# Graph layer combining gated attention and graph convolution on normalised features

A Trainium2 kernel in raw Bass, and a series of changes to it. Each change is traced through the code, then its result is given.

The kernel normalises 2048 rows of 256 features in nine units of tiles, applies a ReLU, and splits operands into float16 high and low parts so that two or three matmuls stand for one finer product. One instruction stream per engine is written in its own block: `sync` and `gpsimd` start the loads and stores, `scalar` and `vector` prepare operands and read PSUM, and `tensor` does transposes and matmuls. The first phase projects each tile (`wide`), forms attention scores and starts the adjacency product. The second phase builds masked exponentials in rings of slots and accumulates attention and convolution per pair of output tiles, then gates, squashes and adds the input. Counting semaphores order every hand-over between engines, including the reuse of PSUM banks and ring slots.

## The inputs

The reference program's inputs, by name, type and shape:

~~~text
x: float32 [2048, 256]
adj: float32 [2048, 2048]
L0_gnn_W_sa: float32 [256, 256]
L0_gnn_a_sa: float32 [1, 512]
L0_gnn_W_gcnb: float32 [256, 256]
L0_gnn_b_gcnb: float32 [256]
L0_gnn_Wa: float32 [1, 512]
L0_gnn_ba: float32 [1]
L0_gnn_Wb: float32 [1, 512]
L0_gnn_bb: float32 [1]
~~~

## The kernel

This version passes the check below.

~~~python
from contextlib import ExitStack
import math
import concourse.bass as bass
from concourse import mybir
F32 = mybir.dt.float32
F16 = mybir.dt.float16
ALU = mybir.AluOpType
ACT = mybir.ActivationFunctionType
P = 128
N = 2048
D = 256
NT = N // P
KT = D // P
GT = 4
NG = NT // GT
CW = 512
NC = N // CW
NPAIR = NT // 2
JP = NT // 2
NE = NC * JP
ZRING = 3
LAG = 2
ESLOT = 12
ADJ = 3
AGG = 3
BANK = 512
H_SCALE = 2.0 ** 8
W_SCALE = 2.0 ** 5
PROD = H_SCALE * W_SCALE
MV_SCALE = 2.0 ** 4
E_SCALE = 2.0 ** 15
FAR = 60000.0
LN_EPS = 1e-5
SUM_EPS = 1e-5
SLOPE = 0.01
CA, CB, SL, SR = range(4)
NX = 4
WA = D + NX
WG = D + 2
C_AVEC, C_WT = 0, 4
C_END = C_WT + KT * D
R_BAB, R_BIAS = 0, 2
R_END = R_BIAS + D
WARM = 7
UNITS = ((0, 1), (1, 2), (2, 4), (4, 6), (6, 8), (8, 10), (10, 12), (12, 14), (14, 16))
NU = len(UNITS)
SL_PARTS = ((0, 4), (4, 16))
SL_UNIT = 4
SL_BANKS = (2, 0)
SL_COLS = slice(BANK - P, BANK)
X_PARTS = ((0, 1), (1, 2), (2, 4), (4, 6), (6, 8), (8, 12), (12, 16))
WIDE_BANKS = (6, 2)
B_BANKS = (4, 6, 4, 4)
ADJ_PIECES = ((0, 0, 2), (0, 2, 4), (0, 4, 8), (0, 8, 12), (0, 12, 16), (1, 0, 8), (1, 8, 16), (2, 0, 8), (2, 8, 16), (3, 0, 8), (3, 8, 16))
def x_part(u):
    return next(i for i, (lo, hi) in enumerate(X_PARTS) if lo <= UNITS[u][0] < hi)
def piece_of(c, j):
    return next(i for i, (pc, lo, hi) in enumerate(ADJ_PIECES) if pc == c and lo <= j < hi)
def build(nc, x, adj_t, w_wide, w_post, consts, rows, sl_line, out):
    with ExitStack() as ctx:
        def sb(name, shape, dt):
            return ctx.enter_context(nc.sbuf_tensor(name, shape, dt))
        def sem(name):
            return ctx.enter_context(nc.semaphore(name))
        ps = ctx.enter_context(nc.psum_tensor("ps", [P, 8, BANK], F32))
        wa_sb = sb("wa_sb", [P, KT, WG], F32)
        wg_sb = sb("wg_sb", [P, KT, WG], F32)
        c_sb = sb("c_sb", [P, C_END], F32)
        r_sb = sb("r_sb", [P, R_END], F32)
        wa_hi = sb("wa_hi", [P, KT, WA], F16)
        wa_lo = sb("wa_lo", [P, KT, WA], F16)
        wg_hi = sb("wg_hi", [P, KT, WG], F16)
        wg_lo = sb("wg_lo", [P, KT, WG], F16)
        ident = sb("ident", [P, P], F32)
        table = sb("table", [P, 1], F32)
        log_e = sb("log_e", [P, 1], F32)
        log_s = sb("log_s", [P, 1], F32)
        power = sb("power", [P, 2], F32)
        x_sb = sb("x_sb", [P, NT, D], F32)
        stats = sb("stats", [P, NT, 6], F32)
        mean_var = sb("mean_var", [P, NT, 2], F32)
        var_s = sb("var_s", [P, NT], F32)
        neg_mean = sb("neg_mean", [P, NT], F32)
        rstd = sb("rstd", [P, NT], F32)
        shift = sb("shift", [P, NT], F32)
        nat_hi = sb("nat_hi", [P, NT, D], F16)
        nat_lo = sb("nat_lo", [P, NT, D], F16)
        mv_hi = sb("mv_hi", [P, NT, D + 2], F16)
        mv_lo = sb("mv_lo", [P, NT, D + 2], F16)
        exs = sb("exs", [P, NT, NX], F32)
        factor_l = sb("factor_l", [P, NT], F32)
        scale_a = sb("scale_a", [P, NT], F32)
        column = sb("column", [P, NT], F32)
        eps_col = sb("eps_col", [P, NT], F32)
        gate_c = sb("gate_c", [P, NT, 2], F32)
        sl_row = sb("sl_row", [P, N], F32)
        adj16 = sb("adj16", [P, ADJ, NT, CW], F16)
        e_hi = sb("e_hi", [P, 2 * ESLOT, CW], F16)
        e_lo = sb("e_lo", [P, 2 * ESLOT, CW], F16)
        h0t_hi = e_hi[:, 16:24, :].rearrange("p (k s) n -> p k (s n)", k=KT)
        h0t_lo = e_lo[:, 16:24, :].rearrange("p (k s) n -> p k (s n)", k=KT)
        zeros = e_hi[:, 0, :]
        z = sb("z", [P, ZRING, 2, CW], F32)
        far = sb("far", [P, 2, 2, CW], F16)
        agg_hi = sb("agg_hi", [P, AGG, KT, CW], F16)
        agg_lo = sb("agg_lo", [P, AGG, KT, CW], F16)
        gate_in = sb("gate_in", [P, 2, 2, 2], F32)
        gate_t = sb("gate_t", [P, 2, 2, 2], F32)
        gate_b = sb("gate_b", [P, 2, 2], F32)
        den = sb("den", [P, 2, 2], F32)
        rden = sb("rden", [P, 2, 2], F32)
        weight_a = sb("weight_a", [P, 2, 2], F32)
        part_b = sb("part_b", [P, 2, D], F32)
        sl_turn = [part_b[0:hi - lo, h, 0:P] for h, (lo, hi) in enumerate(SL_PARTS)]
        gated_b = sb("gated_b", [P, 2, 2, D], F32)
        logit = sb("logit", [P, 2, 2, D], F32)
        res = sb("res", [P, 2, 2, D], F32)
        x_landed = [sem(f"x_landed{i}") for i in range(len(X_PARTS))]
        x_back = [sem(f"x_back{g}") for g in range(NG)]
        wa_landed = sem("wa_landed")
        wg_landed = sem("wg_landed")
        rows_landed = sem("rows_landed")
        adj_landed = [sem(f"adj_landed{i}") for i in range(len(ADJ_PIECES))]
        res_free = [sem(f"res_free{s}") for s in range(2)]
        ident_ready = sem("ident_ready")
        consts_ready = sem("consts_ready")
        c_landed = sem("c_landed")
        wl_product = sem("wl_product")
        zeros_ready = sem("zeros_ready")
        wa_high = sem("wa_high")
        wl_high = sem("wl_high")
        wa_low = sem("wa_low")
        wa_ready = sem("wa_ready")
        wg_high = sem("wg_high")
        wg_ready = sem("wg_ready")
        stats_done = sem("stats_done")
        moments_done = sem("moments_done")
        var_ready = sem("var_ready")
        rstd_ready = sem("rstd_ready")
        norm_ready = sem("norm_ready")
        h0_done = sem("h0_done")
        nat_high = sem("nat_high")
        nat_ready = sem("nat_ready")
        turned = sem("turned")
        h0t_high = sem("h0t_high")
        h0t_ready = sem("h0t_ready")
        wide_product = sem("wide_product")
        exs_ready = sem("exs_ready")
        factors_done = sem("factors_done")
        scales_ready = sem("scales_ready")
        mv_high = sem("mv_high")
        mv_ready = sem("mv_ready")
        column_done = sem("column_done")
        column_high = sem("column_high")
        narrow_ready = sem("narrow_ready")
        sl_turned = sem("sl_turned")
        sl_moved = sem("sl_moved")
        sl_stored = [sem(f"sl_stored{h}") for h in range(2)]
        sl_ready = [sem(f"sl_ready{h}") for h in range(2)]
        xh_ready = sem("xh_ready")
        b_done = sem("b_done")
        agg_high = sem("agg_high")
        agg_ready = sem("agg_ready")
        far_ready = sem("far_ready")
        z_done = sem("z_done")
        exp_done = sem("exp_done")
        e_high = sem("e_high")
        e_ready = sem("e_ready")
        e_used = sem("e_used")
        post_product = sem("post_product")
        gate_arg = sem("gate_arg")
        b_read = sem("b_read")
        gate_tanh = sem("gate_tanh")
        gate_b_done = sem("gate_b_done")
        b_gated = sem("b_gated")
        a_done = sem("a_done")
        den_done = sem("den_done")
        rden_done = sem("rden_done")
        weight_done = sem("weight_done")
        a_read = sem("a_read")
        tanh_done = sem("tanh_done")
        res_ready = sem("res_ready")
        wt_sb = c_sb[:, C_WT:C_END].rearrange("p (k d) -> p k d", k=KT)
        wl_bank = ps[:, 7, 0:2 * KT].rearrange("p (k n) -> p k n", k=KT)
        last_halves = (slice(D // 2, D), slice(0, D // 2))
        last_banks = (3, 1)
        def turn_bank(u):
            n = (UNITS[u][1] - UNITS[u][0]) * P
            return ps[:, u % 2, 0:KT * n].rearrange("p (k n) -> p k n", k=KT)
        def h0t_cols(tile, u):
            return tile[:, :, UNITS[u][0] * P:UNITS[u][1] * P]
        def wide_bank(t):
            return WIDE_BANKS[t // 2 % 2] + t % 2
        block = ctx.enter_context(nc.Block())
        @block.sync
        def _(sp):
            def load_x(i):
                lo, hi = X_PARTS[i]
                sp.dma_start(x_sb[:, lo:hi, :], x[:, lo:hi, :]).then_inc(x_landed[i], 16)
            load_x(0)
            load_x(1)
            load_x(2)
            sp.dma_start(wa_sb[:, :, :], w_wide).then_inc(wa_landed, 16)
            sp.dma_start(c_sb[:, :], consts).then_inc(c_landed, 16)
            load_x(3)
            sp.wait_ge(x_landed[2], 16)
            load_x(4)
            sp.wait_ge(x_landed[3], 16)
            load_x(5)
            sp.wait_ge(x_landed[4], 16)
            load_x(6)
            sp.wait_ge(x_landed[6], 16)
            sp.dma_start(wg_sb[:, :, :], w_post).then_inc(wg_landed, 16)
            sp.dma_start(r_sb[:, :], rows).then_inc(rows_landed, 16)
            def sl_store(h):
                lo, hi = SL_PARTS[h]
                sp.wait_ge(sl_moved, h + 1)
                sp.dma_start(sl_line[lo * P:hi * P].rearrange("(t i) -> t i", i=P), sl_turn[h]).then_inc(sl_stored[h], 16)
            def sl_spread(h):
                sp.wait_ge(sl_stored[h], 16)
                part = slice(SL_PARTS[h][0] * P, SL_PARTS[h][1] * P)
                sp.dma_start(sl_row[:, part], sl_line[part].partition_broadcast(P)).then_inc(sl_ready[h], 16)
            sl_store(0)
            sl_spread(0)
            sl_store(1)
            sp.wait_ge(turned, NU)
            sp.wait_ge(nat_ready, NPAIR)
            for g in range(NG):
                ts = slice(g * GT, (g + 1) * GT)
                sp.dma_start(x_sb[:, ts, :], x[:, ts, :]).then_inc(x_back[g], 16)
            sl_spread(1)
            for p in range(NPAIR - 1):
                sp.wait_ge(res_ready, p + 1)
                sp.dma_start(out[:, 2 * p:2 * p + 2, :], res[:, p % 2, :, :]).then_inc(res_free[p % 2], 16)
            sp.wait_ge(res_ready, NPAIR)
            sp.dma_start(out[:, NT - 2, :], res[:, 1, 0, :]).then_inc(res_free[1], 16)
            for k, cols in enumerate(last_halves):
                sp.wait_ge(res_ready, NPAIR + 1 + k)
                sp.dma_start(out[:, NT - 1, cols], res[:, 1, 1, cols]).then_inc(res_free[1], 16)
            sp.wait_ge(res_free[0], 16 * (NPAIR // 2))
            sp.wait_ge(res_free[1], 16 * (NPAIR // 2 + 2))
        @block.gpsimd
        def _(pool):
            def load_adj(i):
                c, lo, hi = ADJ_PIECES[i]
                pool.dma_start(adj16[:, c % ADJ, lo:hi, :], adj_t[c, :, lo:hi, :]).then_inc(adj_landed[i], 16)
            def norms(u):
                ts = slice(*UNITS[u])
                pool.wait_ge(var_ready, u + 1)
                pool.tensor_tensor(rstd[:, ts], var_s[:, ts], power[:, 0:UNITS[u][1] - UNITS[u][0]], ALU.pow).then_inc(rstd_ready, 1)
                pool.wait_ge(rstd_ready, u + 1)
                pool.tensor_tensor(shift[:, ts], neg_mean[:, ts], rstd[:, ts], ALU.mult).then_inc(norm_ready, 1)
            pool.memset(power[:, :], -0.5).then_inc(ident_ready, 1)
            pool.memset(ident[:, :], 0.0).then_inc(ident_ready, 1)
            pool.wait_ge(ident_ready, 2)
            pool.affine_select(out=ident[:, :], in_=ident[:, :], compare_op=ALU.not_equal, fill=1.0,
                               base=0, pattern=[[-1, P]], channel_multiplier=1).then_inc(ident_ready, 1)
            pool.wait_ge(x_landed[0], 16)
            load_adj(0)
            norms(0)
            norms(1)
            load_adj(1)
            norms(2)
            load_adj(2)
            norms(3)
            load_adj(3)
            norms(4)
            load_adj(4)
            norms(5)
            norms(6)
            load_adj(5)
            norms(7)
            norms(8)
            load_adj(6)
            load_adj(7)
            load_adj(8)
            pool.wait_ge(scales_ready, NPAIR)
            pool.tensor_scalar(column[:, :], scale_a[:, :], PROD, None, ALU.mult).then_inc(column_done, 1)
            pool.wait_ge(column_done, 1)
            pool.tensor_copy(mv_hi[:, :, D], column[:, :]).then_inc(column_high, 1)
            pool.wait_ge(column_high, 1)
            pool.tensor_tensor(mv_lo[:, :, D], column[:, :], mv_hi[:, :, D], ALU.subtract).then_inc(narrow_ready, 1)
            pool.wait_ge(factors_done, 1)
            pool.tensor_scalar(eps_col[:, :], factor_l[:, :], SUM_EPS * E_SCALE * MV_SCALE, None, ALU.mult)
            pool.wait_ge(rows_landed, 16)
            for m in range(2):
                ins = pool.tensor_scalar(gate_c[:, :, m], exs[:, :, CA + m], r_sb[:, R_BAB + m:R_BAB + m + 1], None, ALU.add)
            ins.then_inc(narrow_ready, 1)
            pool.wait_ge(b_done, 1)
            pool.wait_ge(far_ready, JP)
            load_adj(9)
            load_adj(10)
        @block.scalar
        def _(act):
            def h0_tiles(u):
                act.wait_ge(norm_ready, u + 1)
                for t in range(*UNITS[u]):
                    act.activation(x_sb[:, t, :], x_sb[:, t, :], ACT.Relu, bias=shift[:, t:t + 1],
                                   scale=rstd[:, t:t + 1]).then_inc(h0_done, 1)
            def h0t_highs(u):
                act.wait_ge(turned, u + 1)
                act.activation(h0t_cols(h0t_hi, u), turn_bank(u), ACT.Copy).then_inc(h0t_high, 1)
            def nat_highs(p):
                ts = slice(2 * p, 2 * p + 2)
                act.wait_ge(h0_done, 2 * p + 2)
                act.activation(nat_hi[:, ts, :], x_sb[:, ts, :], ACT.Copy).then_inc(nat_high, 1)
            def mv_highs(p):
                act.wait_ge(exs_ready, p + 1)
                if p == SL_UNIT - 1:
                    sl_lines(0)
                act.activation(scale_a[:, 2 * p:2 * p + 2], exs[:, 2 * p:2 * p + 2, SR], ACT.Exp, bias=log_s[:, 0:1],
                               scale=-SLOPE).then_inc(scales_ready, 1)
                act.wait_ge(scales_ready, p + 1)
                for t in range(2 * p, 2 * p + 2):
                    act.activation(mv_hi[:, t, 0:D], ps[:, wide_bank(t), 0:D], ACT.Copy,
                                   scale=scale_a[:, t:t + 1]).then_inc(mv_high, 1)
            def sl_lines(h):
                act.wait_ge(sl_turned, h + 1)
                act.activation(sl_turn[h], ps[0:SL_PARTS[h][1] - SL_PARTS[h][0], SL_BANKS[h], SL_COLS], ACT.Copy).then_inc(sl_moved, 1)
            def agg_highs(c):
                act.wait_ge(b_done, c + 1)
                if c >= AGG:
                    act.wait_ge(post_product, 2 * (c - AGG) + 2)
                bank = B_BANKS[c]
                act.activation(agg_hi[:, c % AGG, :, :], ps[:, bank:bank + 2, :], ACT.Copy, scale=1.0 / H_SCALE)\
                    .then_inc(agg_high, 1)
            def act_exp(n):
                act.wait_ge(z_done, n + 1)
                act.activation(z[:, n % ZRING, :, :], z[:, n % ZRING, :, :], ACT.Exp, bias=log_e[:, 0:1],
                               scale=SLOPE - 1.0).then_inc(exp_done, 1)
            def act_high(n):
                if n >= ESLOT:
                    act.wait_ge(e_used, n - ESLOT + 1)
                elif n == 8:
                    act.wait_ge(wide_product, NT)
                act.wait_ge(exp_done, n + 1)
                s = 2 * (n % ESLOT)
                act.activation(e_hi[:, s:s + 2, :], z[:, n % ZRING, :, :], ACT.Copy).then_inc(e_high, 1)
            def half_added(g):
                xs = x_sb[:, g * GT:(g + 1) * GT, :]
                act.wait_ge(x_back[g], 16)
                act.activation(xs, xs, ACT.Copy, bias=0.5).then_inc(xh_ready, 1)
            def gates(p):
                act.wait_ge(gate_arg, p + 1)
                if p >= 2:
                    act.wait_ge(weight_done, p - 1)
                act.activation(gate_t[:, p % 2, :, :], gate_in[:, p % 2, :, :], ACT.Tanh, scale=0.5).then_inc(gate_tanh, 1)
            def gated(p):
                act.wait_ge(b_read, p + 1)
                act.wait_ge(gate_b_done, p + 1)
                if p >= 2:
                    act.wait_ge(a_read, p - 1)
                for q in range(2):
                    ins = act.activation(gated_b[:, p % 2, q, :], part_b[:, q, :], ACT.Copy, scale=gate_b[:, p % 2, q:q + 1])
                ins.then_inc(b_gated, 1)
            def squashed(p, n, q=slice(0, 2), cols=slice(0, D)):
                act.wait_ge(a_read, n + 1)
                act.activation(logit[:, p % 2, q, cols], logit[:, p % 2, q, cols], ACT.Tanh, scale=0.25).then_inc(tanh_done, 1)
            act.wait_ge(consts_ready, 1)
            act.activation(table[:, :], log_e[:, :], ACT.Exp)
            h0_tiles(0)
            h0_tiles(1)
            h0t_highs(0)
            h0t_highs(1)
            h0_tiles(2)
            nat_highs(0)
            nat_highs(1)
            h0t_highs(2)
            h0_tiles(3)
            mv_highs(0)
            nat_highs(2)
            for p in range(1, NPAIR):
                if p + 1 < NPAIR:
                    h0t_highs(p + 2)
                if p + 2 < NPAIR:
                    h0_tiles(p + 3)
                    nat_highs(p + 2)
                mv_highs(p)
            act.activation(factor_l[:, :], exs[:, :, SL], ACT.Exp, scale=SLOPE).then_inc(factors_done, 1)
            agg_highs(0)
            sl_lines(1)
            act.wait_ge(wg_landed, 16)
            act.activation(wg_hi[:, :, :], wg_sb[:, :, :], ACT.Copy, scale=W_SCALE).then_inc(wg_high, 1)
            for n in range(NE):
                act_exp(n)
                if n >= 1:
                    act_high(n - 1)
                if n in (2, 3, 4):
                    half_added(n - 2)
                if n == 6:
                    agg_highs(1)
                    half_added(3)
                if n == 10:
                    agg_highs(2)
                    gates(0)
                if n == 11:
                    gated(0)
                if n == 13:
                    gates(1)
                if n == 14:
                    gated(1)
                    squashed(0, 0)
                if n == 16:
                    squashed(1, 1)
                if n == 19:
                    agg_highs(3)
                for p in range(2, 6):
                    if n == 4 * p + 10:
                        gates(p)
                    if n == 4 * p + 11:
                        gated(p)
                    if n == 4 * p + 14 and n < NE:
                        squashed(p, p)
            act_high(NE - 1)
            for p in range(2, 6):
                if 4 * p + 10 >= NE:
                    gates(p)
                if 4 * p + 11 >= NE:
                    gated(p)
                if 4 * p + 14 >= NE:
                    squashed(p, p)
            gates(6)
            gated(6)
            squashed(6, 6)
            gates(7)
            gated(7)
            squashed(7, 7, slice(0, 1))
            for k, cols in enumerate(last_halves):
                squashed(7, 8 + k, slice(1, 2), cols)
        @block.vector
        def _(dve):
            dve.memset(zeros, 0.0).then_inc(zeros_ready, 1)
            dve.memset(log_e[:, :], math.log(E_SCALE))
            dve.memset(log_s[:, :], math.log(MV_SCALE / PROD)).then_inc(consts_ready, 1)
            def moments(u):
                lo, hi = UNITS[u]
                dve.wait_ge(x_landed[x_part(u)], 16)
                for t in range(lo, hi):
                    dve.bn_stats(stats[:, t, :], x_sb[:, t, :]).then_inc(stats_done, 1)
                for t in range(lo, hi):
                    dve.wait_ge(stats_done, t + 1)
                    dve.bn_aggr(mean_var[:, t, :], stats[:, t, :]).then_inc(moments_done, 1)
                dve.wait_ge(moments_done, hi)
                dve.tensor_scalar(neg_mean[:, lo:hi], mean_var[:, lo:hi, 0], -1.0, None, ALU.mult)
                dve.tensor_scalar(var_s[:, lo:hi], mean_var[:, lo:hi, 1], LN_EPS, H_SCALE ** -2, ALU.add, ALU.mult)\
                    .then_inc(var_ready, 1)
            def w_wide():
                dve.wait_ge(wa_landed, 16)
                dve.tensor_scalar(wa_hi[:, :, 0:WG], wa_sb[:, :, :], W_SCALE, None, ALU.mult).then_inc(wa_high, 1)
                dve.wait_ge(wa_high, 1)
                dve.scalar_tensor_tensor(out=wa_lo[:, :, 0:WG], in0=wa_sb[:, :, :], scalar=W_SCALE, in1=wa_hi[:, :, 0:WG],
                                         op0=ALU.mult, op1=ALU.subtract).then_inc(wa_low, 1)
            def w_scores():
                dve.wait_ge(wl_product, 1)
                dve.tensor_scalar(wa_hi[:, :, WG:WA], wl_bank, W_SCALE, None, ALU.mult).then_inc(wl_high, 1)
                dve.wait_ge(wl_high, 1)
                dve.scalar_tensor_tensor(out=wa_lo[:, :, WG:WA], in0=wl_bank, scalar=W_SCALE, in1=wa_hi[:, :, WG:WA],
                                         op0=ALU.mult, op1=ALU.subtract).then_inc(wa_ready, 1)
            def w_post_low():
                dve.wait_ge(wg_high, 1)
                dve.scalar_tensor_tensor(out=wg_lo[:, :, :], in0=wg_sb[:, :, :], scalar=W_SCALE, in1=wg_hi[:, :, :],
                                         op0=ALU.mult, op1=ALU.subtract).then_inc(wg_ready, 1)
            def h0t_lows(u):
                dve.wait_ge(h0t_high, u + 1)
                dve.tensor_tensor(h0t_cols(h0t_lo, u), turn_bank(u), h0t_cols(h0t_hi, u), ALU.subtract).then_inc(h0t_ready, 1)
            def nat_lows(p):
                ts = slice(2 * p, 2 * p + 2)
                dve.wait_ge(nat_high, p + 1)
                dve.tensor_tensor(nat_lo[:, ts, :], x_sb[:, ts, :], nat_hi[:, ts, :], ALU.subtract).then_inc(nat_ready, 1)
            def narrow_results(p):
                bank = wide_bank(2 * p)
                dve.wait_ge(wide_product, 2 * p + 2)
                dve.tensor_scalar(exs[:, 2 * p:2 * p + 2, :], ps[:, bank:bank + 2, D:D + NX], 1.0 / PROD, None, ALU.mult)\
                    .then_inc(exs_ready, 1)
            def mv_lows(p):
                for t in range(2 * p, 2 * p + 2):
                    dve.wait_ge(mv_high, t + 1)
                    dve.scalar_tensor_tensor(out=mv_lo[:, t, 0:D], in0=ps[:, wide_bank(t), 0:D],
                                             scalar=scale_a[:, t:t + 1], in1=mv_hi[:, t, 0:D],
                                             op0=ALU.mult, op1=ALU.subtract).then_inc(mv_ready, 1)
            def agg_lows(c):
                dve.wait_ge(agg_high, c + 1)
                bank = B_BANKS[c]
                dve.scalar_tensor_tensor(out=agg_lo[:, c % AGG, :, :], in0=ps[:, bank:bank + 2, :], scalar=1.0 / H_SCALE,
                                         in1=agg_hi[:, c % AGG, :, :], op0=ALU.mult, op1=ALU.subtract).then_inc(agg_ready, 1)
            def dve_far(n):
                c, j = n // JP, 2 * (n % JP)
                dve.wait_ge(adj_landed[piece_of(c, j)], 16)
                if n >= 2:
                    dve.wait_ge(z_done, n - 1)
                dve.tensor_scalar(far[:, n % 2, :, :], adj16[:, c % ADJ, j:j + 2, :], -FAR, FAR, ALU.mult, ALU.add)\
                    .then_inc(far_ready, 1)
            def dve_z(n):
                c, j = n // JP, 2 * (n % JP)
                if j == 0:
                    dve.wait_ge(sl_ready[min(c, 1)], 16)
                if n >= ZRING:
                    dve.wait_ge(e_ready, n - ZRING + 1)
                dve.wait_ge(far_ready, n + 1)
                for u in range(2):
                    ins = dve.scalar_tensor_tensor(out=z[:, n % ZRING, u, :], in0=sl_row[:, c * CW:(c + 1) * CW],
                                                   scalar=exs[:, j + u, SR:SR + 1], in1=far[:, n % 2, u, :],
                                                   op0=ALU.add, op1=ALU.max)
                ins.then_inc(z_done, 1)
            def dve_low(n):
                dve.wait_ge(e_high, n + 1)
                s = 2 * (n % ESLOT)
                dve.tensor_tensor(e_lo[:, s:s + 2, :], z[:, n % ZRING, :, :], e_hi[:, s:s + 2, :], ALU.subtract)\
                    .then_inc(e_ready, 1)
            def b_parts(p):
                dve.wait_ge(post_product, p + 1)
                if p == 0:
                    dve.wait_ge(narrow_ready, 2)
                if p >= 2:
                    dve.wait_ge(gate_tanh, p - 1)
                dve.scalar_tensor_tensor(out=gate_in[:, p % 2, :, :], in0=ps[:, 6:8, D:D + 2], scalar=1.0 / W_SCALE,
                                         in1=gate_c[:, 2 * p:2 * p + 2, :], op0=ALU.mult, op1=ALU.add).then_inc(gate_arg, 1)
                if p >= 1:
                    dve.wait_ge(b_gated, p)
                bias = r_sb[:, R_BIAS:R_BIAS + D].rearrange("p (o d) -> p o d", o=1).broadcast_to([P, 2, D])
                dve.scalar_tensor_tensor(out=part_b[:, :, :], in0=ps[:, 6:8, 0:D], scalar=1.0 / W_SCALE, in1=bias,
                                         op0=ALU.mult, op1=ALU.add).then_inc(b_read, 1)
            def b_gates(p):
                dve.wait_ge(gate_tanh, p + 1)
                if p >= 2:
                    dve.wait_ge(b_gated, p - 1)
                dve.tensor_scalar(gate_b[:, p % 2, :], gate_t[:, p % 2, :, 1], 1.0, None, ALU.add).then_inc(gate_b_done, 1)
            def a_weights(p, n, done, q=slice(0, 2)):
                s = p % 2
                ts = slice(2 * p + q.start, 2 * p + q.stop)
                banks = slice(2 * s + q.start, 2 * s + q.stop)
                dve.wait_ge(a_done, done)
                dve.tensor_tensor(den[:, s, q], ps[:, banks, D], eps_col[:, ts], ALU.add).then_inc(den_done, 1)
                dve.wait_ge(den_done, n + 1)
                dve.reciprocal(rden[:, s, q], den[:, s, q]).then_inc(rden_done, 1)
                dve.wait_ge(rden_done, n + 1)
                dve.scalar_tensor_tensor(out=weight_a[:, s, q], in0=gate_t[:, s, q, 0], scalar=1.0, in1=rden[:, s, q],
                                         op0=ALU.add, op1=ALU.mult).then_inc(weight_done, 1)
            def logits(p, n, q=range(2)):
                s = p % 2
                dve.wait_ge(weight_done, n + 1)
                dve.wait_ge(b_gated, p + 1)
                if p >= 2:
                    dve.wait_ge(res_ready, p - 1)
                for qq in q:
                    ins = dve.scalar_tensor_tensor(out=logit[:, s, qq, :], in0=ps[:, 2 * s + qq, 0:D],
                                                   scalar=weight_a[:, s, qq:qq + 1], in1=gated_b[:, s, qq, :],
                                                   op0=ALU.mult, op1=ALU.add)
                ins.then_inc(a_read, 1)
            def results(p, n, q=slice(0, 2), cols=slice(0, D)):
                s = p % 2
                dve.wait_ge(tanh_done, n + 1)
                if p >= 2:
                    dve.wait_ge(res_free[s], 16 * (p // 2))
                if p == 0:
                    dve.wait_ge(xh_ready, NG)
                ts = slice(2 * p + q.start, 2 * p + q.stop)
                dve.scalar_tensor_tensor(out=res[:, s, q, cols], in0=logit[:, s, q, cols], scalar=0.5, in1=x_sb[:, ts, cols],
                                         op0=ALU.mult, op1=ALU.add).then_inc(res_ready, 1)
            def a_side(p):
                a_weights(p, p, p + 1)
                logits(p, p)
            moments(0)
            moments(1)
            moments(2)
            w_wide()
            h0t_lows(0)
            w_scores()
            h0t_lows(1)
            moments(3)
            nat_lows(0)
            narrow_results(0)
            nat_lows(1)
            h0t_lows(2)
            moments(4)
            mv_lows(0)
            for p in range(1, NPAIR):
                if p + 1 < NPAIR:
                    nat_lows(p + 1)
                if p > 1:
                    mv_lows(p - 1)
                if p + 4 < NU:
                    moments(p + 4)
                narrow_results(p)
                if p + 1 < NPAIR:
                    h0t_lows(p + 2)
            mv_lows(NPAIR - 1)
            agg_lows(0)
            w_post_low()
            dve_far(0)
            for n in range(NE):
                if n + 1 < NE:
                    dve_far(n + 1)
                dve_z(n)
                if n >= LAG:
                    dve_low(n - LAG)
                if n == 7:
                    agg_lows(1)
                if n == 10:
                    b_parts(0)
                    agg_lows(2)
                if n == 11:
                    b_gates(0)
                if n == 13:
                    a_side(0)
                    b_parts(1)
                if n == 14:
                    b_gates(1)
                if n == 15:
                    results(0, 0)
                    a_side(1)
                if n == 17:
                    results(1, 1)
                if n == 20:
                    agg_lows(3)
                for p in range(2, 6):
                    if n == 4 * p + 10:
                        b_parts(p)
                    if n == 4 * p + 11:
                        b_gates(p)
                    if n == 4 * p + 13:
                        a_side(p)
                    if n == 4 * p + 15:
                        results(p, p)
            for n in range(NE - LAG, NE):
                dve_low(n)
            for p in range(2, 6):
                if 4 * p + 10 >= NE:
                    b_parts(p)
                if 4 * p + 11 >= NE:
                    b_gates(p)
                if 4 * p + 13 >= NE:
                    a_side(p)
                if 4 * p + 15 >= NE:
                    results(p, p)
            b_parts(6)
            b_gates(6)
            a_side(6)
            results(6, 6)
            b_parts(7)
            b_gates(7)
            a_weights(7, 7, 8, slice(0, 1))
            logits(7, 7, range(1))
            results(7, 7, slice(0, 1))
            a_weights(7, 8, 9, slice(1, 2))
            for k, cols in enumerate(last_halves):
                dve.wait_ge(weight_done, 9)
                dve.wait_ge(a_done, 9 + k)
                dve.scalar_tensor_tensor(out=logit[:, 1, 1, cols], in0=ps[:, last_banks[k], cols],
                                         scalar=weight_a[:, 1, 1:2], in1=gated_b[:, 1, 1, cols],
                                         op0=ALU.mult, op1=ALU.add).then_inc(a_read, 1)
                results(7, 8 + k, slice(1, 2), cols)
        @block.tensor
        def _(pe):
            three = [(k, a, b) for k in range(KT) for a, b in ((0, 0), (0, 1), (1, 0))]
            h0t = (h0t_hi, h0t_lo)
            wa2 = (wa_hi, wa_lo)
            wg2 = (wg_hi, wg_lo)
            nat = (nat_hi, nat_lo)
            agg = (agg_hi, agg_lo)
            def turn(u):
                if u >= 2:
                    pe.wait_ge(h0t_ready, u - 1)
                for t in range(*UNITS[u]):
                    pe.wait_ge(h0_done, t + 1)
                    for k in range(KT):
                        cols = slice((t - UNITS[u][0]) * P, (t - UNITS[u][0] + 1) * P)
                        ins = pe.transpose(turn_bank(u)[:, k, cols], x_sb[:, t, k * P:(k + 1) * P], ident[:, :])
                ins.then_inc(turned, 1)
            def wide_part(t, cols, part=((0, 0), (0, 1), (1, 0))):
                for a, b in part:
                    for k in range(KT):
                        ins = pe.matmul(ps[:, wide_bank(t), cols], h0t[a][:, k, t * P:(t + 1) * P], wa2[b][:, k, cols],
                                        start=((a, b) == (0, 0) and k == 0), stop=(a == 1 and k == KT - 1))
                return ins
            def wide(u):
                pe.wait_ge(h0t_ready, u + 1)
                if u == 1:
                    pe.wait_ge(wa_ready, 1)
                for t in range(*UNITS[u]):
                    if t >= 4:
                        pe.wait_ge(mv_ready, t - 3)
                    if t == UNITS[SL_UNIT][0]:
                        sl_lines(0)
                    wide_part(t, slice(0, WA)).then_inc(wide_product, 1)
            def sl_lines(h):
                lo, hi = SL_PARTS[h]
                pe.wait_ge(exs_ready, hi // 2)
                pe.transpose(ps[0:hi - lo, SL_BANKS[h], SL_COLS], exs[:, lo:hi, SL], ident[:, :]).then_inc(sl_turned, 1)
            def b_half(c, j, h):
                for k in range(KT):
                    ins = pe.matmul(ps[:, B_BANKS[c] + k, :], nat[h][:, j, k * P:(k + 1) * P],
                                    adj16[:, c % ADJ, j, :], start=(j == 0 and h == 0), stop=(j == NT - 1 and h == 1))
                if j == NT - 1 and h == 1:
                    ins.then_inc(b_done, 1)
            def b_pair(p):
                for h in range(2):
                    pe.wait_ge((nat_high, nat_ready)[h], p + 1)
                    for j in range(2 * p, 2 * p + 2):
                        if h == 0:
                            pe.wait_ge(adj_landed[piece_of(0, j)], 16)
                        b_half(0, j, h)
            def b_products(c, j0, j1):
                if j0 == 0 and c == 1:
                    pe.wait_ge(mv_ready, NT - 2)
                if j0 == 0 and c >= 2:
                    pe.wait_ge(agg_ready, 1 if c == 2 else 3)
                for j in range(j0, j1):
                    pe.wait_ge(adj_landed[piece_of(c, j)], 16)
                    b_half(c, j, 0)
                    b_half(c, j, 1)
            def post(p):
                c, pr = p // 2, p % 2
                if p == 0:
                    pe.wait_ge(wg_ready, 1)
                    pe.wait_ge(agg_ready, 2)
                else:
                    pe.wait_ge(b_read, p)
                    pe.wait_ge(agg_ready, c + 1)
                for q in range(2):
                    cols = slice((2 * pr + q) * P, (2 * pr + q + 1) * P)
                    for i, (k, a, b) in enumerate(three):
                        ins = pe.matmul(ps[:, 6 + q, 0:WG], agg[a][:, c % AGG, k, cols], wg2[b][:, k, :],
                                        start=(i == 0), stop=(i == len(three) - 1))
                ins.then_inc(post_product, 1)
            def a_products(bank, c, j, tile, cols=slice(0, D + 1)):
                s = (2 * (c * JP + j // 2)) % (2 * ESLOT) + j % 2
                i1 = slice(tile * P, (tile + 1) * P)
                pe.matmul(ps[:, bank, cols], e_hi[:, s, i1], mv_lo[:, j, cols], start=(j == 0), stop=False)
                pe.matmul(ps[:, bank, cols], e_hi[:, s, i1], mv_hi[:, j, cols], start=False, stop=False)
                return pe.matmul(ps[:, bank, cols], e_lo[:, s, i1], mv_hi[:, j, cols], start=False, stop=(j == NT - 1))
            def a_pair(p):
                c, pr = p // 2, p % 2
                if p == 0:
                    pe.wait_ge(sl_moved, 2)
                    pe.wait_ge(narrow_ready, 1)
                    pe.wait_ge(mv_ready, NT)
                if p >= 2:
                    pe.wait_ge(a_read, p - 1)
                for j in range(NT):
                    if j % 2 == 0 and pr == 0:
                        pe.wait_ge(e_ready, c * JP + j // 2 + 1)
                    for q in range(2):
                        ins = a_products(2 * (p % 2) + q, c, j, 2 * pr + q)
                    if j == NT - 1:
                        ins.then_inc(a_done, 1)
                    elif j % 2 == 1 and pr == 1:
                        ins.then_inc(e_used, 1)
                    if j == NT // 2:
                        post(p)
            def last_pair():
                p, c = NPAIR - 1, NC - 1
                pe.wait_ge(a_read, p - 1)
                for j in range(NT):
                    ins = a_products(2, c, j, 2)
                    if j == NT // 2:
                        post(p)
                ins.then_inc(a_done, 1)
                for k, cols in enumerate(last_halves):
                    if k == 1:
                        pe.wait_ge(a_read, p)
                    width = D // 2 + (1 if k == 0 else 0)
                    for j in range(NT):
                        ins = a_products(last_banks[k], c, j, 3, slice(cols.start, cols.start + width))
                    ins.then_inc(a_done, 1)
            def warm(count, cols=BANK):
                for i in range(count):
                    pe.matmul(ps[:, 6, 0:cols], zeros[:, 0:P], zeros[:, 0:cols], start=True, stop=True)
            pe.wait_ge(zeros_ready, 1)
            warm(WARM)
            pe.wait_ge(stats_done, 1)
            warm(1)
            pe.wait_ge(var_ready, 1)
            warm(2)
            pe.wait_ge(norm_ready, 1)
            warm(1)
            pe.wait_ge(ident_ready, 3)
            turn(0)
            warm(1)
            turn(1)
            pe.wait_ge(wa_high, 1)
            pe.wait_ge(h0t_high, 1)
            wide_part(0, slice(0, WG), ((0, 0),))
            pe.wait_ge(c_landed, 16)
            for k in range(KT):
                for m in range(KT):
                    ins = pe.matmul(wl_bank[:, k, :], wt_sb[:, m, k * P:(k + 1) * P],
                                    c_sb[:, C_AVEC + 2 * m:C_AVEC + 2 * m + 2], start=(m == 0), stop=(m == KT - 1))
            ins.then_inc(wl_product, 1)
            pe.wait_ge(wa_low, 1)
            wide_part(0, slice(0, WG), ((0, 1),))
            pe.wait_ge(h0t_ready, 1)
            wide_part(0, slice(0, WG), ((1, 0),))
            wide(1)
            wide_part(0, slice(WG, WA)).then_inc(wide_product, 1)
            turn(2)
            b_pair(0)
            for p in range(1, NPAIR):
                b_pair(p)
                if p + 1 < NPAIR:
                    turn(p + 2)
                wide(p + 1)
            b_products(1, 0, 4)
            pe.wait_ge(h0t_ready, NU)
            sl_lines(1)
            b_products(1, 4, 16)
            b_products(2, 0, 16)
            a_pair(0)
            a_pair(1)
            b_products(3, 0, 16)
            for p in range(2, NPAIR - 1):
                a_pair(p)
            last_pair()
def kernel(x, adj, L0_gnn_W_sa, L0_gnn_a_sa, L0_gnn_W_gcnb, L0_gnn_b_gcnb, L0_gnn_Wa, L0_gnn_ba, L0_gnn_Wb, L0_gnn_bb):
    import numpy as np
    import concourse.bacc as bacc
    from concourse.bass_utils import run_bass_kernel_spmd
    x, adj, w_sa, a_sa, w_g, b_g, w_a, b_a, w_b, b_b = (np.asarray(a) for a in (
        x, adj, L0_gnn_W_sa, L0_gnn_a_sa, L0_gnn_W_gcnb, L0_gnn_b_gcnb, L0_gnn_Wa, L0_gnn_ba, L0_gnn_Wb, L0_gnn_bb))
    left = np.stack([w_a.reshape(2, D)[0], w_b.reshape(2, D)[0]], axis=1)
    right = np.stack([w_a.reshape(2, D)[1], w_b.reshape(2, D)[1]], axis=1)
    w_wide = np.concatenate([w_sa, right], axis=1).reshape(KT, P, WG).transpose(1, 0, 2)
    w_post = np.concatenate([w_g, left], axis=1).reshape(KT, P, WG).transpose(1, 0, 2)
    wt = w_sa.T.reshape(KT, P, D).transpose(1, 0, 2).reshape(P, KT * D)
    a_vec = a_sa.reshape(2, KT, P).transpose(2, 1, 0).reshape(P, 2 * KT)
    consts = np.concatenate([a_vec, wt], axis=1)
    rows = np.concatenate([np.broadcast_to(v.reshape(1, -1), (P, v.size)) for v in (b_a, b_b, b_g)], axis=1)
    x_l = x.reshape(NT, P, D).transpose(1, 0, 2)
    adj_t = adj.reshape(NC, CW, NT, P).transpose(0, 3, 2, 1)
    arrays = {"x": x_l, "adj_t": adj_t, "w_wide": w_wide, "w_post": w_post, "consts": consts, "rows": rows}
    arrays = {f"in_{k}": np.ascontiguousarray(v) for k, v in arrays.items()}
    nc = bacc.Bacc("TRN2", target_bir_lowering=False, num_devices=1)
    args = [nc.dram_tensor(k, v.shape, mybir.dt.from_np(v.dtype), kind="ExternalInput").ap() for k, v in arrays.items()]
    out = nc.dram_tensor("out", (P, NT, D), F32, kind="ExternalOutput").ap()
    sl_line = nc.dram_tensor("sl_line", (N,), F32, kind="Internal").ap()
    build(nc, *args, sl_line, out)
    got = run_bass_kernel_spmd(nc, [arrays], core_ids=[0])
    return np.asarray(got.results[0]["out"]).transpose(1, 0, 2).reshape(N, D)
~~~

## The check

Each version is built for the chip and then run in the instruction-level simulator with its race detector on. The run must end, and the outputs must be finite and agree with the reference within bounds. A version can fail by a data race (a PSUM bank conflict among them), a semaphore race, a deadlock, NaN or inf, wrong values, a read of memory that it has not written, or a refusal by the build. The simulator fills memory that was never written with NaN and refuses most reads of bytes that still belong to an earlier tile.

## Change 1, to the kernel above

~~~diff
--- before.py
+++ after.py
@@ -366,8 +366,8 @@
             nat_highs(0)
             nat_highs(1)
             h0t_highs(2)
+            mv_highs(0)
             h0_tiles(3)
-            mv_highs(0)
             nat_highs(2)
             for p in range(1, NPAIR):
                 if p + 1 < NPAIR:
@@ -565,10 +565,10 @@
             moments(2)
             w_wide()
             h0t_lows(0)
+            h0t_lows(1)
             w_scores()
-            h0t_lows(1)
+            nat_lows(0)
             moments(3)
-            nat_lows(0)
             narrow_results(0)
             nat_lows(1)
             h0t_lows(2)
@@ -667,11 +667,10 @@
                         cols = slice((t - UNITS[u][0]) * P, (t - UNITS[u][0] + 1) * P)
                         ins = pe.transpose(turn_bank(u)[:, k, cols], x_sb[:, t, k * P:(k + 1) * P], ident[:, :])
                 ins.then_inc(turned, 1)
-            def wide_part(t, cols, part=((0, 0), (0, 1), (1, 0))):
-                for a, b in part:
-                    for k in range(KT):
-                        ins = pe.matmul(ps[:, wide_bank(t), cols], h0t[a][:, k, t * P:(t + 1) * P], wa2[b][:, k, cols],
-                                        start=((a, b) == (0, 0) and k == 0), stop=(a == 1 and k == KT - 1))
+            def wide_part(t, cols):
+                for i, (k, a, b) in enumerate(three):
+                    ins = pe.matmul(ps[:, wide_bank(t), cols], h0t[a][:, k, t * P:(t + 1) * P],
+                                    wa2[b][:, k, cols], start=(i == 0), stop=(i == len(three) - 1))
                 return ins
             def wide(u):
                 pe.wait_ge(h0t_ready, u + 1)
@@ -778,19 +777,16 @@
             turn(0)
             warm(1)
             turn(1)
-            pe.wait_ge(wa_high, 1)
-            pe.wait_ge(h0t_high, 1)
-            wide_part(0, slice(0, WG), ((0, 0),))
             pe.wait_ge(c_landed, 16)
             for k in range(KT):
                 for m in range(KT):
                     ins = pe.matmul(wl_bank[:, k, :], wt_sb[:, m, k * P:(k + 1) * P],
                                     c_sb[:, C_AVEC + 2 * m:C_AVEC + 2 * m + 2], start=(m == 0), stop=(m == KT - 1))
             ins.then_inc(wl_product, 1)
+            warm(3, P)
+            pe.wait_ge(h0t_ready, 1)
             pe.wait_ge(wa_low, 1)
-            wide_part(0, slice(0, WG), ((0, 1),))
-            pe.wait_ge(h0t_ready, 1)
-            wide_part(0, slice(0, WG), ((1, 0),))
+            wide_part(0, slice(0, WG))
             wide(1)
             wide_part(0, slice(WG, WA)).then_inc(wide_product, 1)
             turn(2)
~~~

The change moves `mv_highs(0)` ahead of `h0_tiles(3)`, reorders early vector steps, and issues tile 0's first `wide_part` as one k-ordered run after `wl_product` and three extra `warm` matmuls. Two things are to be checked: whether every wait before `exs_ready` reaches 1 can be met while `mv_highs(0)` holds back `h0_tiles(3)`, and whether `wide_part(0, slice(0, WG))` overwrites what `warm` leaves in bank 6.

`mv_highs(0)` waits for `exs_ready` 1, which `narrow_results(0)` raises after `wide_product` 2. PE makes those two increments in `wide(1)` and `wide_part(0, slice(WG, WA))`, after waits on `c_landed`, `h0t_ready` 1 and 2, `wa_low` and `wa_ready`. `c_landed` is a load; vector supplies the rest from `w_wide()`, `h0t_lows(0)`, `h0t_lows(1)` and `w_scores()`, which need `turned` 2 and `wl_product` 1, both earlier on PE.

Vector then needs `nat_high` 1, queued on scalar before `mv_highs(0)`, and `x_landed[3]`, a load. Scalar's own `h0t_highs(2)` needs `turn(2)`, which asks for `h0t_ready` 1 and for `h0_done` 3 and 4. The first wait for `h0_done` 5 is in `turn(3)`, later in the PE loop, so holding back `h0_tiles(3)` closes no circle.

Each `warm` matmul has `start=True, stop=True`, so bank 6 holds no open group. The list `three` has six entries; the first starts and the sixth stops, all over columns 0 to 257. That start overwrites what `warm` left there. The dropped waits on `wa_high` and `h0t_high` are implied by `wa_low` and `h0t_ready` 1. The later start on columns 258 and 259 clears written-bits, not the finished data.

Verdict: it passes the check.

Result: the version passed the check.

## Change 2, on top of change 1

~~~diff
--- before.py
+++ after.py
@@ -664,12 +664,11 @@
                 for t in range(*UNITS[u]):
                     pe.wait_ge(h0_done, t + 1)
                     for k in range(KT):
-                        cols = slice((t - UNITS[u][0]) * P, (t - UNITS[u][0] + 1) * P)
-                        ins = pe.transpose(turn_bank(u)[:, k, cols], x_sb[:, t, k * P:(k + 1) * P], ident[:, :])
+                        ins = pe.transpose(turn_bank(u)[:, t - UNITS[u][0], k, :], x_sb[:, t, k * P:(k + 1) * P], ident[:, :])
                 ins.then_inc(turned, 1)
             def wide_part(t, cols):
                 for i, (k, a, b) in enumerate(three):
-                    ins = pe.matmul(ps[:, wide_bank(t), cols], h0t[a][:, k, t * P:(t + 1) * P],
+                    ins = pe.matmul(ps[:, wide_bank(t), cols], h0t[a][:, t, k, :],
                                     wa2[b][:, k, cols], start=(i == 0), stop=(i == len(three) - 1))
                 return ins
             def wide(u):
~~~

The change makes `turn` and `wide_part` index `turn_bank(u)` and `h0t` by tile, then by half `k`, then by a full last axis. Two things are to be checked: whether `turn_bank`, `h0t_hi` and `h0t_lo` are views with the four axes these indices name, and whether `h0t_highs` and `h0t_lows`, through `h0t_cols`, store each tile where `wide_part` reads it.

`turn_bank(u)` returns `ps[:, u % 2, 0:KT * n].rearrange("p (k n) -> p k n", k=KT)`. The integer bank index drops an axis, and the rearrange leaves three: partition, half, and column within the unit. `turn` now writes `turn_bank(u)[:, t - UNITS[u][0], k, :]`, which names four. The views `h0t_hi` and `h0t_lo` are built with `"p (k s) n -> p k (s n)"`, so they too have three axes: 128 partitions, 2 halves, 2048 columns. No tile axis exists in any of them.

`h0t_cols` still takes `tile[:, :, UNITS[u][0] * P:UNITS[u][1] * P]`, so scalar and vector store tile `t`, half `k` at columns from `t * P` of row `k`. The new read `h0t[a][:, t, k, :]` is a second fault, four indices into three axes.

The scalar and vector blocks are traced first and use these views only in the unchanged three-axis forms. In the tensor block, `turn(0)` comes before any `wide_part`. Its first `pe.transpose` therefore meets the extra index first, and the build stops there.

Verdict: the build refuses it.

Result: the version was refused by the build.

~~~text
IndexError: too many indices for AP: access pattern is 3-dimensional, but 4 were indexed
  line 831, in kernel: build(nc, *args, sl_line, out)
  line 653, in build: @block.tensor
  line 776, in _: turn(0)
  line 667, in turn: ins = pe.transpose(turn_bank(u)[:, t - UNITS[u][0], k, :], x_sb[:, t, k * P:(k + 1) * P], ident[:, :])
~~~

## Change 3, to the kernel above

~~~diff
--- before.py
+++ after.py
@@ -565,10 +565,10 @@
             moments(2)
             w_wide()
             h0t_lows(0)
+            h0t_lows(1)
             w_scores()
-            h0t_lows(1)
+            nat_lows(0)
             moments(3)
-            nat_lows(0)
             narrow_results(0)
             nat_lows(1)
             h0t_lows(2)
@@ -778,19 +778,16 @@
             turn(0)
             warm(1)
             turn(1)
-            pe.wait_ge(wa_high, 1)
-            pe.wait_ge(h0t_high, 1)
-            wide_part(0, slice(0, WG), ((0, 0),))
             pe.wait_ge(c_landed, 16)
             for k in range(KT):
                 for m in range(KT):
                     ins = pe.matmul(wl_bank[:, k, :], wt_sb[:, m, k * P:(k + 1) * P],
                                     c_sb[:, C_AVEC + 2 * m:C_AVEC + 2 * m + 2], start=(m == 0), stop=(m == KT - 1))
             ins.then_inc(wl_product, 1)
+            warm(3, P)
+            pe.wait_ge(h0t_ready, 1)
             pe.wait_ge(wa_low, 1)
-            wide_part(0, slice(0, WG), ((0, 1),))
-            pe.wait_ge(h0t_ready, 1)
-            wide_part(0, slice(0, WG), ((1, 0),))
+            wide_part(0, slice(0, WG))
             wide(1)
             wide_part(0, slice(WG, WA)).then_inc(wide_product, 1)
             turn(2)
~~~

The change moves `h0t_lows(1)` before `w_scores` and `nat_lows(0)` before `moments(3)`, and replaces tile 0's three partial `wide_part` calls with three `warm` matmuls and one full call. Two things are to be checked: whether `h0t_ready` and `wa_low` cover every operand of that call once the `wa_high` and `h0t_high` waits are gone, and whether the new vector order leaves no cycle of waits.

The full call reads `h0t_hi`, `h0t_lo`, and columns 0 to 257 of `wa_hi` and `wa_lo`. `h0t_ready` 1 comes from `h0t_lows(0)`, which itself waits for `h0t_high` 1, so both halves of tile 0 are stored. `wa_low` comes from the instruction that follows the wait for `wa_high` 1, so both weight parts are stored. The removed waits are implied. In bank 6 the `warm` matmuls each start and stop. The call's six products start once, at (0, 0) with `k == 0`, and stop at (1, 0) with `k == 1`.

`h0t_lows(1)` needs `h0t_high` 2, hence `turned` 2 from `turn(1)`, which PE issues before the matmuls that raise `wl_product`. `w_scores()` then needs `wl_product` from PE, which rests on `c_landed`. `nat_lows(0)` needs `nat_high` 1; scalar reaches it after `h0_tiles(2)`, whose `norm_ready` 3 rests on `moments(2)`, already done. `moments(3)` first matters to `norms(3)` and through it to `h0_tiles(3)`, which is later on scalar. Every wait points to earlier work, so no cycle forms.

Verdict: it passes the check.

Result: the version passed the check.
